# A change to a kernel

A Trainium2 kernel in Tile for eight cores. Each change is traced through the code before it is run; then its result is given, and at the end why.

## The inputs

From the reference program:

~~~python
kernel_name = 'mk_adaln_d1_jaxref_r8_2598e1'
~~~

The reference program's inputs, by name, type and shape, before any split over the cores:

~~~text
L0_attn_x: bfloat16 [16, 256, 256]
L0_attn_w0: bfloat16 [2, 128, 128]
L0_attn_w1: bfloat16 [2, 128, 128]
L0_attn_w2: bfloat16 [2, 128, 128]
L0_attn_W_qkv: bfloat16 [256, 768]
L0_attn_W_lr: bfloat16 [256, 6]
L0_attn_b_lr: bfloat16 [6]
L0_attn_W_proj: bfloat16 [256, 256]
L0_attn_onorm_w: bfloat16 [128]
L0_ffn_gate_w: bfloat16 [64, 256]
L0_ffn_w_gate: bfloat16 [64, 176, 256]
L0_ffn_w_up: bfloat16 [64, 176, 256]
L0_ffn_w_down: bfloat16 [64, 256, 176]
L0_ffn_sh_gate: bfloat16 [352, 256]
L0_ffn_sh_up: bfloat16 [352, 256]
L0_ffn_sh_down: bfloat16 [256, 352]
L0_c: bfloat16 [16, 256]
L0_wmod: bfloat16 [256, 1536]
~~~

## The kernel

This version passes the check below. Parts that the changes do not touch are left out, as marked.

~~~python
import concourse.bass as bass
from concourse import mybir
from concourse.libnrt import PhysicalAddress, get_dma_mask_from_physical, logical_to_physical_core_id
F32 = mybir.dt.float32
BF = mybir.dt.bfloat16
I32 = mybir.dt.int32
CUT = 32
NOV = 128 - CUT
ALU = mybir.AluOpType
ACT = mybir.ActivationFunctionType
AX = mybir.AxisListType
GROUPS = [list(range(8))]
NSA, NSB, NSC = 3.4375, -4.78125, 2.03125
LR0 = -4.600165843963623
KW, EW, DT, SW = 368, 992, 1984, 2240
MESH = ("core_a", "core_b", "hbm")
class Merge:
    def __init__(self):
        self.free, self.done, self.last, self.prev, self.slots = {}, {}, {}, {}, {}
    def tile(self, t, tag, bufs):
        h = self.slots.setdefault(tag, [])
        if len(h) >= bufs:
            self.prev[t.tensor.name] = h[-bufs]
        h.append(t.tensor.name)
    @staticmethod
    def cost(e, name, out, ins):
        n = out.free_size()
        for a in ins:
            n = max(n, a.free_size())
        if e == "PE":
            return max(0.03, out.free_size() / 1200.0)
        bf = all(a.dtype == BF for a in [out] + ins)
        if e == "Activation":
            return (0.053 if ins[0].space == "PSUM" else 0.1) + n * 0.00083 + (0.09 if len(ins) > 1 else 0)
        if e == "Pool":
            return 0.35 + 0.16 * n if name == "pow" else 0.08 + n * (0.0019 if bf else 0.0023)
        return 0.065 + n * (0.00055 if bf and name != "stt" else 0.00105)
    @staticmethod
    def span(a):
        row = 1
        for n in a.tensor.shape[1:]:
            row *= n
        if not isinstance(a.offset, int):
            return 0, row
        lo = a.offset % row
        return lo, lo + 1 + sum((n - 1) * st for st, n in a.ap[1:])
    def look(self, op):
        (eng, (out, ins), nm), a, k = op
        t = self.free.get(eng, 0.0)
        for x in ins:
            lo, hi = self.span(x)
            for (l, h, e), f in self.done.get(x.tensor.name, {}).items():
                if l < hi and lo < h:
                    lag = (0.0 if e == "PE" else 0.12) if e == eng else {"PE": 0.22, "Activation": 0.19, "Pool": 0.08}.get(e, 0.15)
                    t = max(t, f + lag)
# ... lines 56 to 63 left out
    def put(self, op):
        (eng, (out, ins), nm), a, k = op
        t, f = self.look(op)
        self.free[eng] = f
        lo, hi = self.span(out)
        d = self.done.setdefault(out.tensor.name, {})
        for key in [q for q in d if lo <= q[0] and q[1] <= hi]:
            del d[key]
        d[lo, hi, eng] = f
        for x in [out] + ins:
            self.last.setdefault(x.tensor.name, {})[self.span(x) + (eng,)] = f
        self.now = t
def input_shard_spec():
    return {
        "L0_attn_x": (MESH, None, None),
        "L0_c": (MESH, None),
    }
def kernel(tc, ins, outs):
    nc = tc.nc
    V, S, G, T, Y = nc.vector, nc.scalar, nc.gpsimd, nc.tensor, nc.sync
# ... lines 84 to 88 left out
    C = ctx.enter_context(tc.sbuf_pool(name="const", bufs=1))
    def ct(shape, dt, name):
        return C.tile(shape, dt, name=name, tag=name)
    xt = ct([128, 4, 256], BF, "xt")
    cT = ct([128, 2, 2], BF, "cT")
    EV = ctx.enter_context(tc.sbuf_pool(name="every", bufs=2))
    wmod = EV.tile([128, 2, 1536], BF, name="wmod", tag="ev", bufs=2)
    actx = ExitStack()
    W = actx.enter_context(tc.sbuf_pool(name="stage", bufs=1))
    def at(shape, dt, name, bufs=1):
        return W.tile(shape, dt, name=name, tag=name, bufs=bufs)
# ... lines 100 to 106 left out
    shn = W.tile([128, 2, 3, 256], BF, name="shn")
    shdn = W.tile([128, 2, 352], BF, name="shdn")
    wmv = ins["L0_wmod"][:, :].rearrange("(k p) m -> p k m", p=128)
    S.dma_start(out=cT[:, :, 0], in_=ins["L0_c"][0].rearrange("(k p) -> p k", p=128), allow_slow_non_contiguous=True)
    S.dma_start(out=wmod[:, :, 0:512], in_=wmv[:, :, 0:512])
# ... lines 112 to 119 left out
    def late_loads():
        Y.dma_start(out=wmod[:, :, 512:1536], in_=wmv[:, :, 512:1536])
        Y.dma_start(out=wp[:], in_=ins["L0_attn_W_proj"][:, :].rearrange("(h p) m -> p h m", p=128))
        Y.dma_start(out=onw[:], in_=ins["L0_attn_onorm_w"][:].unsqueeze(1), allow_slow_non_contiguous=True)
        Y.dma_start(out=gwn[:], in_=ins["L0_ffn_gate_w"][:, :])
        for j, src in enumerate(("L0_ffn_sh_gate", "L0_ffn_sh_up")):
            Y.dma_start(out=shn[:, j, 0:2], in_=ins[src][0:256, :].rearrange("(r p) d -> p r d", p=128))
            Y.dma_start(out=shn[0:96, j, 2], in_=ins[src][256:352, :])
        Y.dma_start(out=shdn[:], in_=ins["L0_ffn_sh_down"][:, :].rearrange("(h p) f -> p h f", p=128))
    MG = Merge()
# ... lines 130 to 133 left out
    ENG = {id(V): "DVE", id(S): "Activation", id(G): "Pool", id(T): "PE"}
    TYP = {"DVE": mybir.EngineType.DVE, "Activation": mybir.EngineType.Activation, "Pool": mybir.EngineType.Pool, "PE": mybir.EngineType.PE}
    def OP(fn, *a, **k):
        if fn is mm or fn == T.transpose:
            return ("PE", (a[0], [a[1], a[2]]), "mm"), (fn, a), k
        name = fn.__name__
        ins = [k[q] for q in ("in_", "in0", "in1", "in_to_replace", "in_values", "scale", "scalar", "scalar1") if q in k and hasattr(k[q], "tensor")]
        out = k["out"] if "out" in k else a[0]
        if k.get("op") is ALU.pow:
            name = "pow"
        if name == "scalar_tensor_tensor":
            name = "stt"
        return (ENG[id(fn.__self__)], (out, ins), name), (fn, a), k
    def issue(op):
        (_, (fn, a), k) = op
        fn(*a, **k)
    def run(g):
        for op in g:
            if callable(op):
                op()
            elif op is not None:
                issue(op)
    def merge(streams):
        live = [[g, pen, None, al] for g, pen, al in streams]
        while live:
            call = None
            with tc.manual_schedule(engines=set(TYP.values())):
                while live and call is None:
                    best = None
                    for st_ in list(live):
                        if st_[2] is None:
                            try:
                                st_[2] = next(st_[0])
                            except StopIteration:
                                live.remove(st_)
                                continue
                        if isinstance(st_[2], float):
                            st_[1], st_[2] = st_[2], None
                            again = True
                            continue
                        if st_[2] is None:
                            continue
                        if callable(st_[2]):
                            key = -1.0
                        else:
                            t0_, t1_ = MG.look(st_[2])
                            key = t0_ + st_[1] + (st_[3] * (t1_ - t0_) if len(st_) > 3 else 0.0)
                        if best is None or key < best[0]:
                            best = (key, st_)
                    if best is None:
                        continue
                    op, best[1][2] = best[1][2], None
                    if callable(op):
                        call = op
                    else:
                        MG.put(op)
                        issue(op)
            if call is not None:
                call()
# ... lines 193 to 210 left out
    def consts2():
        G.memset(bdo[:], 0.0)
        G.memset(bdo[0:64, 0:64], 1.0)
        G.memset(bdo[64:128, 64:128], 1.0)
        G.tensor_copy(out=bdof[:], in_=bdo[:])
    def consts3():
        G.memset(mLT[:], 1.0)
        G.affine_select(out=mLT[:], in_=mLT[:], compare_op=ALU.is_gt, fill=0.0, base=0, pattern=[[1, 128]], channel_multiplier=-1)
        G.memset(mBL[:], 0.0)
        G.memset(mBL[0:64, 64:128], 1.0)
        G.tensor_tensor(out=mLE[:], in0=bdo[:], in1=mBL[:], op=ALU.add)
        G.iota(out=iota[:], pattern=[[1, 32]], base=0, channel_multiplier=0, allow_small_or_imprecise_dtypes=True)
        G.memset(ltab[:], 0.0)
        for r in range(1, 8):
            G.memset(ltab[:, r, 0:r], 1.0)
# ... lines 226 to 234 left out
    K = actx.enter_context(tc.sbuf_pool(name="work", bufs=1))
    def wt(shape, dt, name, bufs=1):
        t = K.tile(shape, dt, name=name, tag=name, bufs=bufs)
        MG.tile(t[:], name, bufs)
        return t
    pctx = ExitStack()
    PS = pctx.enter_context(tc.psum_pool(name="psA", bufs=1))
    def pp(shape, dt, name, tag, bufs=1):
        t = PS.tile(shape, dt, name=name, tag=tag, bufs=bufs)
        MG.tile(t[:], "ps" + tag, bufs)
        return t
    def pG(name, h):
        return pp([128, 3, 128], F32, name, f"G{h}", 2)
    def pS(shape, dt, name):
        return pp(shape, dt, name, "S")
    def pO_(shape, dt, name):
        return pp(shape, dt, name, "O")
    def pC(shape, dt, name, h=0):
        return pp(shape, dt, name, f"C{h}")
    def mm(o, l, r, start=True, stop=True):
        T.matmul(o, l, r, start=start, stop=stop, skip_group_check=True)
    def modmm(j):
        pm = pO_([128, 512], F32, "pm")
        for q in range(2):
            for k in range(2):
                yield OP(mm, pm[:], csb[:, q, k, :], wmod[:, k, 512 * j:512 * j + 512], start=(q + k == 0), stop=(q + k == 2))
        yield OP(S.copy, out=modb[:, 2 * j:2 * j + 2, :].rearrange("p a b -> p (a b)"), in_=pm[:])
    def modclamp():
        yield OP(V.tensor_scalar, out=modb[:, 4], in0=modb[:, 4], scalar1=1.0, scalar2=None, op0=ALU.add)
        sgn = wt([128, 256], F32, "t0")
        for j in (2, 5):
            yield OP(V.tensor_scalar, out=sgn[:], in0=modb[:, j], scalar1=0.0, scalar2=2.0, op0=ALU.is_ge, op1=ALU.mult)
            yield OP(V.scalar_tensor_tensor, out=modb[:, j], in0=modb[:, j], scalar=-1.0, in1=modb[:, j], op0=ALU.mult, op1=ALU.max)
            yield OP(V.tensor_scalar, out=modb[:, j], in0=modb[:, j], scalar1=0.25, scalar2=None, op0=ALU.max)
            yield OP(V.scalar_tensor_tensor, out=modb[:, j], in0=sgn[:], scalar=-1.0, in1=modb[:, j], op0=ALU.add, op1=ALU.mult)
    def layernorm(src, sh, sc, out_ap, tag, lo=None, E=None):
        st = wt([128, 6], F32, "st", 2)
        yield OP(V.bn_stats, out=st[:], in_=src)
        mv = wt([128, 2], F32, "mv", 2)
        yield OP(V.bn_aggr, out=mv[:], in_=st[:])
        ve = wt([128, 1], F32, "ve", 2)
        yield OP(V.tensor_scalar, out=ve[:], in0=mv[:, 1:2], scalar1=1e-5, scalar2=None, op0=ALU.add)
        rs = wt([128, 1], F32, "rs", 2)
        yield OP(G.tensor_tensor, out=rs[:], in0=ve[:], in1=mhalf[:, 0:1], op=ALU.pow)
        z = wt([128, 256], F32, "z", 2)
        yield OP(V.tensor_scalar, out=z[:], in0=src, scalar1=mv[:, 0:1], scalar2=rs[:, 0:1], op0=ALU.subtract, op1=ALU.mult)
# ... lines 281 to 288 left out
    R = [wt([128, 2, 3, 128], BF, f"R{h}", bufs=3) for h in range(2)]
# ... lines 290 to 298 left out
        S.copy(out=wl2[:, k, :, 0:2], in_=wv[:, k, :, 0:3:2])
        S.copy(out=wl2[:, k, :, 2:3], in_=wv[:, k, :, 1:2])
# ... lines 301 to 304 left out
    mv = K.tile([128, 4, 2], F32, name="mv4", tag="mv4", bufs=1)
    pl4 = pO_([128, 4, 6], F32, "pl")
    def tileA(ci):
        z = wt([128, 256], F32, "z", 2)
        yield OP(V.scalar_tensor_tensor, out=z[:], in0=xt[:, ci], scalar=mv[:, ci, 0:1], in1=modb[:, 1], op0=ALU.subtract, op1=ALU.mult)
        h1 = wt([128, 256], BF, "h1", 2)
        yield OP(V.scalar_tensor_tensor, out=h1[:], in0=z[:], scalar=rs[:, ci:ci + 1], in1=modb[:, 0], op0=ALU.mult, op1=ALU.add)
        pt = pC([128, 2, 128], BF, "pt")
        for k in range(2):
            yield OP(T.transpose, pt[:, k], h1[:, 128 * k:128 * k + 128], idb[:])
        yield OP(S.copy, out=h1T[:, :, 128 * ci:128 * ci + 128], in_=pt[:])
        for k in range(2):
            yield OP(mm, pl4[:, ci], h1T[:, k, 128 * ci:128 * ci + 128], wl2[:, k].rearrange("p h i -> p (h i)"), start=(k == 0), stop=(k == 1))
    st = K.tile([128, 4, 6], F32, name="st4", tag="st4", bufs=1)
    ve = wt([128, 4], F32, "ve4")
    with tc.high_priority(40000), tc.manual_schedule(engines=set(TYP.values())):
        cs = ct([128, 2, 2], F32, "cs")
        S.activation(out=cs[:], in_=cT[:], func=ACT.Sigmoid)
        cf = ct([128, 2, 2], F32, "cf")
        V.tensor_tensor(out=cf[:], in0=cs[:], in1=cT[:], op=ALU.mult)
        chl = [ct([128, 2, 2], BF, "chi"), ct([128, 2, 2], BF, "clo")]
        V.tensor_copy(out=chl[0][:], in_=cf[:])
        V.tensor_tensor(out=chl[1][:], in0=cf[:], in1=chl[0][:], op=ALU.subtract)
        csb = K.tile([128, 2, 2, 128], BF, name="csb", tag="csb", bufs=1)
# ... lines 329 to 339 left out
        V.tensor_scalar(out=ve[:], in0=mv[:, :, 1], scalar1=1e-5, scalar2=None, op0=ALU.add)
        G.tensor_tensor(out=rs[:], in0=ve[:], in1=mhalf[:, 0:4], op=ALU.pow)
        S.copy(out=modb[:, 0], in_=pm[:, 0:256])
        V.tensor_scalar(out=modb[:, 1], in0=pm[:, 256:512], scalar1=1.0, scalar2=None, op0=ALU.add)
# ... lines 344 to 352 left out
        V.tensor_scalar(out=bI[:], in0=idb[:], scalar1=NSB, scalar2=None, op0=ALU.mult)
    def pro():
        for ci in range(1, 4):
            yield from tileA(ci)
        yield OP(V.tensor_tensor, out=lr[:].rearrange("p c h i -> p c (h i)"), in0=pl4[:], in1=bl2[:].rearrange("p h i -> p (h i)").unsqueeze(1).to_broadcast([128, 4, 6]), op=ALU.add)
        while "sg" not in flags:
            yield None
        lrf = lr[:].rearrange("p a b c -> p (a b c)")
        yield OP(S.activation, out=lrf, in_=lrf, func=ACT.Softplus)
        flags.add("sp")
        yield OP(S.activation, out=warm[:], in_=cs[:, 0, 0:1], func=ACT.Sigmoid)
        for h in range(2):
            yield from norms0(h)
            flags.add(("N", h))
        pgw = pO_([128, 2, 64], BF, "pgw")
        for k in range(2):
            yield OP(T.transpose, pgw[:, k], gwn[:, 128 * k:128 * k + 128], idb[0:64, 0:64])
        yield OP(V.tensor_copy, out=gwT[:], in_=pgw[:])
        yield OP(V.tensor_scalar, out=wp[:], in0=wp[:], scalar1=onw[:, 0:1], scalar2=None, op0=ALU.mult)
        flags.add("pl")
        yield OP(V.tensor_copy, out=lrow[:], in_=ltab[:].rearrange("p a b -> p (a b)")[:, bass.ds(pid * 8, 8)])
# ... lines 374 to 376 left out
    def stageB(ci):
        qkvT[ci] = at([128, 6, 128], BF, "qkvT", 4)
        qkn[ci] = at([128, 6, 128], BF, "qkn", 2)
        LL[ci] = at([128, 2, 3, 128], BF, "LL", 2)
        Kst[ci] = Kbuf[ci % 2]
        sg = wt([128, 6, 128], F32, "sgq")
        qk = qkn[ci]
        n = wt([128, 4], F32, "qn", 2)
        for a, b in ((0, 4), (4, 6)):
            pq = pS([128, b - a, 128], F32, f"pq{a}")
            for k in range(2):
                yield OP(mm, pq[:].rearrange("p a b -> p (a b)"), h1T[:, k, 128 * ci:128 * ci + 128], wqkv[:, k, 128 * a:128 * b], start=(k == 0), stop=(k == 1))
            yield OP(S.activation, out=sg[:, a:b], in_=pq[:], func=ACT.Sigmoid)
            if ci == 0 and a:
                flags.add("sg")
            yield OP(V.tensor_tensor, out=sg[:, 0:4] if a == 0 else qk[:, 4:6], in0=pq[:], in1=sg[:, a:b], op=ALU.mult)
            if a == 0:
                sq = wt([128, 4, 128], F32, "sqq")
                yield OP((V if ci == 0 else G).tensor_tensor, out=sq[:], in0=sg[:, 0:4], in1=sg[:, 0:4], op=ALU.mult)
                yield OP(V.reduce_sum, out=n[:], in_=sq[:], axis=AX.X)
                yield OP(G.tensor_tensor, out=n[:], in0=n[:], in1=half[:, 0:4], op=ALU.pow)
        yield OP(V.tensor_scalar, out=n[:], in0=n[:], scalar1=1e-5, scalar2=None, op0=ALU.add)
        yield OP(V.reciprocal, out=n[:], in_=n[:])
        yield OP(V.tensor_tensor, out=qk[:, 0:4], in0=sg[:, 0:4], in1=n[:].unsqueeze(2).to_broadcast([128, 4, 128]), op=ALU.mult)
        pt = pS([128, 6, 128], BF, "pt6")
        for j in range(6):
            yield OP(T.transpose, pt[:, j], qk[:, j], idb[:])
        yield OP(S.copy, out=qkvT[ci][:], in_=pt[:])
        flags.add(("Q", ci))
        pg = pS([128, 4, 128], F32, "pgs")
        for j in range(4):
            yield OP(mm, pg[:, j], qkvT[ci][:, 2 + j], qkvT[ci][:, 2 + j])
        for b in range(2):
            sl = slice(64 * b, 64 * b + 64)
            yield OP(S.copy, out=Kst[ci][sl, :, 0:2, sl], in_=pg[sl, 0:2, sl].unsqueeze(2).to_broadcast([64, 2, 2, 64]))
            yield OP(S.copy, out=Kst[ci][sl, :, 2, sl], in_=pg[sl, 2:4, sl])
    def stageB2(ci):
        for h in range(2):
            dg = wt([128, 3, 128], BF, "dg")
            yield OP(G.tensor_tensor, out=dg[:], in0=idb[:].unsqueeze(1).to_broadcast([128, 3, 128]),
                            in1=lr[:, ci, h].unsqueeze(2).to_broadcast([128, 3, 128]), op=ALU.mult)
            pll = pS([128, 3, 128], F32, "pll")
            yield OP(mm, pll[:].rearrange("p a b -> p (a b)"), bdo[:], dg[:].rearrange("p a b -> p (a b)"))
            for j in range(3):
                yield OP(S.activation, out=LL[ci][:, h, j], in_=pll[:, j], func=ACT.Copy, scale=lr[:, ci, h, j:j + 1])
    consts2()
    late_loads()
    consts3()
    def norms(h, Rt, scl):
        sq = wt([128, 2, 3, 128], BF, f"sqn{h}")
        yield OP(V.tensor_tensor, out=sq[:], in0=Rt[:], in1=Rt[:], op=ALU.mult)
        pn = pC([128, 4], F32, "pn", h)
        for i in range(2):
            for b in range(2):
                yield OP(mm, pn[:, 2 * i + b:2 * i + b + 1], sq[:, b, i, :], ones[:, 0:1])
        n6 = wt([128, 6], F32, f"nn6{h}")
        yield OP(V.reduce_sum, out=n6[:, 4:6], in_=sq[:, :, 2], axis=AX.X)
# ... lines 434 to 436 left out
            yield OP(V.tensor_tensor, out=n6[:, 0:4], in0=pn[:], in1=scl, op=ALU.mult)
        n6b = wt([128, 6], F32, f"nn6b{h}")
        yield OP(G.tensor_tensor, out=n6b[:], in0=n6[:], in1=half[:, 0:6], op=ALU.pow)
        return n6b
    w0n = ct([128, 2, 6], F32, "w0n")
    iw0n = ct([128, 2, 6], F32, "iw0n")
    def norms0(h):
        n6 = yield from norms(h, R[h], None)
        yield OP(V.tensor_scalar, out=w0n[:, h], in0=n6[:], scalar1=1e-30, scalar2=None, op0=ALU.max)
        yield OP(V.reciprocal, out=iw0n[:, h], in_=w0n[:, h])
    def flat(ap):
        return ap.rearrange("p a b -> p (a b)")
    def cp(dst, src, sc=None):
        if sc is None:
            yield OP(S.copy, out=dst, in_=src)
        else:
            yield OP(S.activation, out=dst, in_=src, func=ACT.Copy, scale=sc)
    def gate(h, ci, R):
        pg = pG("pg", h)
        for i in range(2):
            for b in range(2):
                yield OP(mm, pg[:, i, 64 * b:64 * b + 64], R[:, b, i], qkvT[ci][:, 2 + h, 64 * b:64 * b + 64])
        return pg
    def step(ci, h, R, sig, pg):
        vT = qkvT[ci][:, 4 + h]
        if sig is not None:
            vs = wt([128, 128], BF, f"vTs{h}")
            yield OP(V.tensor_tensor, out=vs[:].rearrange("p (b c) -> p b c", b=2), in0=vT.rearrange("p (b c) -> p b c", b=2),
                     in1=sig["s"][:, 4:6].unsqueeze(2).to_broadcast([128, 2, 64]), op=ALU.mult)
# ... lines 466 to 470 left out
        if sig is None:
            yield OP(S.activation, out=s[:], in_=pg[:, 0], func=ACT.Sigmoid)
            yield OP(V.tensor_copy, out=gh[:], in_=pg[:, 0:2])
        else:
            for b in range(2):
                yield OP(S.activation, out=s[:, 64 * b:64 * b + 64], in_=pg[:, 0, 64 * b:64 * b + 64], func=ACT.Sigmoid, scale=sig["s"][:, b:b + 1])
            yield OP(V.tensor_tensor, out=gh[:].rearrange("p i (b c) -> p (i b) c", b=2), in0=pg[:, 0:2].rearrange("p i (b c) -> p (i b) c", b=2),
                     in1=sig["s"][:, 0:4].unsqueeze(2).to_broadcast([128, 4, 64]), op=ALU.mult)
        dhh = wt([128, 128], BF, f"dhh{h}")
        yield OP(V.tensor_tensor, out=dhh[:], in0=pg[:, 2], in1=gh[:, 1], op=ALU.mult)
        sgm = wt([128, 128], BF, f"sgm{h}")
        yield OP(V.tensor_tensor, out=sgm[:], in0=gh[:, 0], in1=s[:], op=ALU.mult)
        T3 = wt([128, 3, 128], BF, f"T3{h}")
        u = wt([128, 128], BF, f"u{h}")
        yield OP(V.scalar_tensor_tensor, out=u[:], in0=s[:], scalar=-1.0, in1=sgm[:], op0=ALU.add, op1=ALU.mult)
        yield OP(V.tensor_tensor, out=T3[:, 1], in0=pg[:, 2], in1=sgm[:], op=ALU.mult)
        yield OP(V.tensor_tensor, out=u[:], in0=s[:], in1=u[:], op=ALU.subtract)
        yield OP(V.tensor_tensor, out=T3[:, 2], in0=sgm[:], in1=gh[:, 1], op=ALU.mult)
        yield OP(V.tensor_tensor, out=T3[:, 0], in0=dhh[:], in1=u[:], op=ALU.mult)
# ... lines 490 to 496 left out
        for j in (1, 2, 0):
            yield OP(mm, pGr[:, j], T3[:, j], T3[:, j])
        while ("B", ci) not in flags or ("N", h) not in flags:
            yield None
        Kd = wt([128, 3, 128], BF, f"Kd{h}")
        yield OP(V.tensor_tensor, out=Kd[:], in0=pGr[:], in1=LL[ci][:, h], op=ALU.mult)
        pr = wt([128, 3, 128], BF, f"pr{h}")
        yield OP(V.tensor_tensor, out=pr[:], in0=Kd[:], in1=Kst[ci][:, h], op=ALU.mult)
        ptr = pC([128, 8], F32, "ptr", h)
        for j in range(3):
            yield OP(mm, ptr[:, j:j + 1], pr[:, j], ones[:, 0:1])
        tr = wt([128, 3], F32, f"tr{h}")
        yield OP(V.tensor_copy, out=tr[:], in_=ptr[:, 0:3])
# ... lines 510 to 516 left out
        yield OP(V.tensor_scalar, out=n3[:], in0=ptr[:, 4:7], scalar1=0.0, scalar2=None, op0=ALU.max)
        n3b = wt([128, 3], F32, f"n3b{h}")
        yield OP(G.tensor_tensor, out=n3b[:], in0=n3[:], in1=half[:, 0:3], op=ALU.pow)
        pM = pG("pM", h)
        for j in range(3):
            yield OP(mm, pM[:, j], kv[j], ku[j])
        pN = pC([128, 3, 128], BF, "pN", h)
        for j in (2, 0, 1):
            yield OP(T.transpose, pN[:, j], (T3 if j == 2 else Ts)[:, j], idb[:])
        dn = wt([128, 3, 128], BF, f"dn{h}")
        yield OP(V.tensor_scalar, out=n3b[:], in0=n3b[:], scalar1=1e-7, scalar2=None, op0=ALU.add)
        inv = wt([128, 3], F32, f"inv{h}")
        yield OP(V.reciprocal, out=inv[:], in_=n3b[:])
        i2 = wt([128, 3], F32, f"i2{h}")
        yield OP(V.tensor_tensor, out=i2[:], in0=inv[:], in1=inv[:], op=ALU.mult)
        MT = wt([128, 3, 128], BF, f"MT{h}")
        cM = wt([128, 3, 128], BF, f"cM{h}")
        yield OP(V.scalar_tensor_tensor, out=cM[:], in0=pM[:], scalar=NSC, in1=i2[:].unsqueeze(2).to_broadcast([128, 3, 128]), op0=ALU.mult, op1=ALU.mult)
        for j in range(3):
            yield OP(S.activation, out=MT[:, j], in_=pMT[:, j], func=ACT.Copy, scale=i2[:, j:j + 1])
        for j in range(3):
            yield OP(S.activation, out=dn[:, j], in_=pN[:, j], func=ACT.Copy, scale=lr[:, ci, h, j:j + 1])
        pP = pG("pP", h)
        yield OP(mm, flat(pP[:]), idb[:], aI[:, 0:384], start=True, stop=False)
        for j in range(3):
            yield OP(mm, pP[:, j], MT[:, j], bI[:], start=False, stop=False)
            yield OP(mm, pP[:, j], MT[:, j], cM[:, j], start=False, stop=True)
        Pm = wt([128, 3, 128], BF, f"Pm{h}")
        yield from cp(Pm[:], pP[:])
        if sig is not None:
            R1s = wt([128, 2, 128], BF, f"R1s{h}")
            yield OP(G.tensor_tensor, out=R1s[:], in0=R[:, :, 2], in1=sig["s"][:, 4:6].unsqueeze(2).to_broadcast([128, 2, 128]), op=ALU.mult)
            sig["sq"] = wt([128, 4], F32, f"sqs{h}", bufs=2)
            yield OP(G.tensor_tensor, out=sig["sq"][:], in0=sig["s"][:, 0:4], in1=sig["s"][:, 0:4], op=ALU.mult)
            sig["iw0s"] = wt([128, 6], F32, f"iw0ss{h}", bufs=2)
            yield OP(G.tensor_tensor, out=sig["iw0s"][:, 0:4], in0=iw0n[:, h, 0:4], in1=sig["inv"][:, 0:4], op=ALU.mult)
            yield OP(G.tensor_copy, out=sig["iw0s"][:, 4:6], in_=iw0n[:, h, 4:6])
        pL = pG("pL", h)
        for j in range(3):
            yield OP(mm, pL[:, j], Pm[:, j], MT[:, j])
        L1 = wt([128, 3, 128], BF, f"T3{h}")
        yield from cp(L1[:], pL[:])
        pNT = pG("pNT", h)
        for j in range(3):
            yield OP(mm, pNT[:, j], Pm[:, j], L1[:, j])
        NT = wt([128, 3, 128], BF, f"Kd{h}")
        yield from cp(NT[:], pNT[:], NSC)
        def vfill(p, l):
            yield OP(mm, flat(p[:, 0:2]), l, flat(dn[:, 0:2]), start=True, stop=False)
            yield OP(mm, p[:, 2], l, qkn[ci][:, 4 + h], start=False, stop=False)
        Vv = [dn[:, 0], dn[:, 1], qkn[ci][:, 4 + h]]
        Uu = [qkn[ci][:, 2 + h], qkn[ci][:, 2 + h], dn[:, 2]]
        pW = pG("pW", h)
        yield from vfill(pW, bI[:])
        for j in range(3):
            yield OP(mm, pW[:, j], NT[:, j], Vv[j], start=False)
        W1 = wt([128, 3, 128], BF, f"cM{h}")
        yield from cp(W1[:], pW[:], 1.0 / NSC)
        pTV = pG("pTV", h)
        yield from vfill(pTV, aI[:, 0:128])
        pPU = pG("pPU", h)
        for j in range(3):
            yield OP(mm, pPU[:, j], Pm[:, j], Uu[j])
        PU = wt([128, 3, 128], BF, f"pr{h}")
        yield OP(V.tensor_tensor, out=PU[:], in0=pPU[:], in1=inv[:].unsqueeze(2).to_broadcast([128, 3, 128]), op=ALU.mult)
        for j in range(3):
            yield OP(mm, pTV[:, j], NT[:, j], W1[:, j], start=False)
        TV = wt([128, 3, 128], BF, f"MT{h}")
        yield from cp(TV[:], pTV[:])
        Rn = wt([128, 2, 3, 128], BF, f"R{h}", bufs=3)
        for b in range(2):
            pX = pG("pX", h)
            yield OP(mm, flat(pX[:, 0:2]), idb[:], flat(R[:, b, 0:2]), start=True, stop=False)
            yield OP(mm, pX[:, 2], idb[:], R[:, b, 2] if sig is None else R1s[:, b], start=False, stop=False)
            sl = slice(64 * b, 64 * b + 64)
            for j in range(3):
                l, r = (PU, TV) if j < 2 else (TV, PU)
                yield OP(mm, pX[:, j], l[sl, j], r[sl, j], start=False)
            if b == 0:
                yield OP(S.copy, out=Rn[:, b], in_=pX[:])
            else:
                yield OP(V.tensor_copy, out=Rn[:, b], in_=pX[:])
        pgn = None
        if ci < 3 and ("B", ci + 1) in flags:
            pgn = yield from gate(h, ci + 1, Rn)
        n6 = yield from norms(h, Rn, None if sig is None else sig["sq"][:])
        isn = wt([128, 6], F32, f"invs{h}", bufs=2)
        yield OP(V.scalar_tensor_tensor, out=isn[:], in0=n6[:], scalar=1e-5, in1=iw0n[:, h] if sig is None else sig["iw0s"][:], op0=ALU.add, op1=ALU.mult)
        sn = wt([128, 6], F32, f"sig{h}", bufs=4)
        yield OP(V.reciprocal, out=sn[:], in_=isn[:])
# ... lines 607 to 609 left out
        if ci < 3:
            while ("B", ci + 1) not in flags:
                yield None
            if pgn is None:
                pgn = yield from gate(h, ci + 1, Rn)
        return Rn, nw, pgn
    posm = ct([128, 4, 64], BF, "posm")
    wq = ct([128, 4, 64], BF, "wq")
    def perm_out(ap):
        return ap.rearrange("t (p r i) -> t r p i", p=4, r=8)
    def nat_in(ap):
        return ap.rearrange("t (r p i) -> t r p i", r=8, p=4)
    def onehot(E, q, ci):
        return OP(E.tensor_tensor, out=Sgs[q][:, ci], in0=posm[:, ci, 8 * q:8 * q + 8].unsqueeze(2).to_broadcast([128, 8, 32]),
                  in1=iota[:].unsqueeze(1).to_broadcast([128, 8, 32]), op=ALU.is_equal)
    def counts():
        pc = pS([128, 320], F32, "pc")
        for cj in range(4):
            yield OP(mm, pc[:, 0:64], ones[:], sel[:, cj], start=(cj == 0), stop=(cj == 3))
        yield OP(V.tensor_copy, out=cnt[:], in_=pc[:, 0:64])
        for cj in range(4):
            yield OP(mm, pc[0:1, 64 + 64 * cj:128 + 64 * cj], ones[:, 0:1], sel[:, cj])
        states["pc"] = pc
    def opath(ci, R, sig):
        E = V if ci == 3 else G
        s = wt([128, 2, 128], BF, "os")
        gh = wt([128, 2, 2, 128], BF, "ogh")
        sT = wt([128, 2, 128], BF, "osT")
        po = pO_([128, 2, 2, 128], F32, "po")
# ... lines 639 to 642 left out
        for h in range(2):
            yield OP(V.tensor_tensor, out=gh[:, h].rearrange("p i (b c) -> p (i b) c", b=2), in0=po[:, h].rearrange("p i (b c) -> p (i b) c", b=2),
                            in1=sig[h]["s"][:, 0:4].unsqueeze(2).to_broadcast([128, 4, 64]), op=ALU.mult)
        yield OP(S.activation, out=s[:], in_=gh[:, :, 0], func=ACT.Sigmoid)
        if ci == 3:
            flags.add("s3")
        yield OP(V.tensor_tensor, out=sT[:], in0=gh[:, :, 0], in1=gh[:, :, 1], op=ALU.mult)
        yield OP(V.tensor_tensor, out=sT[:], in0=sT[:], in1=s[:], op=ALU.mult)
# ... lines 651 to 654 left out
        w1 = wt([128, 2, 2, 128], BF, "w1nat")
        yield OP(S.copy, out=w1[:], in_=pw[:])
        po2 = pO_([128, 2, 128], F32, "po2")
        for h in range(2):
# ... lines 659 to 665 left out
        yield OP(V.tensor_tensor, out=osq[:], in0=oT[:], in1=oT[:], op=ALU.mult)
# ... lines 667 to 670 left out
        yield OP(V.tensor_scalar, out=rs[:], in0=pms[:], scalar1=1.0 / 128, scalar2=1e-5, op0=ALU.mult, op1=ALU.add)
        yield OP(G.tensor_tensor, out=rs[:], in0=rs[:], in1=mhalf[:, 0:2], op=ALU.pow)
# ... lines 673 to 675 left out
        t0 = wt([128, 256], F32, "t0")
        yield OP(S.activation, out=t0[:], in_=pa[:, 0], func=ACT.Copy, scale=rs[:, 0:1])
        yield OP(V.scalar_tensor_tensor, out=t0[:], in0=pa[:, 1], scalar=rs[:, 1:2], in1=t0[:], op0=ALU.mult, op1=ALU.add)
        yield OP(E.tensor_tensor, out=t0[:], in0=t0[:], in1=modb[:, 2], op=ALU.mult)
        yield OP(E.tensor_tensor, out=x1[:, ci], in0=t0[:], in1=xt[:, ci], op=ALU.add)
# ... lines 681 to 686 left out
        yield OP(V.tensor_copy, out=h2T[:, :, 128 * ci:128 * ci + 128], in_=pt[:, 0:2])
        loT = wt([128, 2, 128], BF, "loT")
        yield OP(S.copy, out=loT[:], in_=pt[:, 2:4])
        pl = pO_([128, 64], F32, "plg")
        for k in range(2):
# ... lines 692 to 694 left out
        yield OP(V.tensor_copy, out=lg[:, ci], in_=pl[:])
        yield OP(V.max, out=mx[:, ci], in_=lg[:, ci])
# ... lines 697 to 699 left out
        yield OP(V.tensor_copy, out=m6[:, 0:6], in_=mx[:, ci, 0:6])
        yield OP(V.tensor_copy, out=m6[:, 6:7], in_=mx[:, ci, 0:1])
        yield OP(V.tensor_copy, out=m6[:, 7:8], in_=mx[:, ci, 0:1])
        rep = wt([128, 64], F32, "rep")
        yield OP(V.match_replace, out=rep[:], in_to_replace=m6[:], in_values=lg[:, ci], imm_value=-3.0e38)
        yield OP(V.tensor_tensor, out=sel[:, ci], in0=rep[:], in1=lg[:, ci], op=ALU.not_equal)
# ... lines 706 to 710 left out
        yield OP(V.scalar_tensor_tensor, out=posf[:], in0=ppo[:], scalar=1.0, in1=sel[:, ci], op0=ALU.add, op1=ALU.mult)
        yield OP(V.tensor_scalar, out=perm_out(posm[:, ci]), in0=nat_in(posf[:]), scalar1=-1.0, scalar2=None, op0=ALU.add)
# ... lines 713 to 717 left out
    def load_pair(p):
        wgn = at([128, 2, 256], BF, "wgn", 2)
        wun = at([128, 2, 256], BF, "wun", 2)
        wgt = at([48, 2, 256], BF, "wgt", 2)
        wut = at([48, 2, 256], BF, "wut", 2)
        wdn = at([128, 2, 2, 176], BF, "wdn", 2)
        es = bass.ds(pidy * 8 + 2 * p, 2)
        for src, full, tail in (("L0_ffn_w_gate", wgn, wgt), ("L0_ffn_w_up", wun, wut)):
            Y.dma_start(out=full[:], in_=ins[src][es, 0:128, :].rearrange("e f d -> f e d"))
            Y.dma_start(out=tail[:], in_=ins[src][es, 128:176, :].rearrange("e f d -> f e d"))
        for h in range(2):
            Y.dma_start(out=wdn[:, h], in_=ins["L0_ffn_w_down"][es, 128 * h:128 * h + 128, :].rearrange("e p f -> p e f"))
        wl[p] = (wgn, wun, wgt, wut, wdn)
    def prep_pair(p, pp_):
        wgn, wun, wgt, wut, wdn = wl[p]
        stg = C.tile([128, SW], BF, name=f"stg{p}", tag="stg", bufs=4)
        yield OP(G.memset, stg[:, DT:DT + 256], 0.0)
        for i in range(2):
            for k in range(2):
                yield OP(G.memset, stg[:, EW * i + KW * k + 304:EW * i + KW * k + 320], 0.0)
        for i in range(2):
            e = i
            ea = stg[:, EW * i:EW * i + EW]
            pe = pp_([128, 960], BF, "pe")
            for k in range(2):
                ks = slice(128 * k, 128 * k + 128)
                b0 = 352 * k
                yield OP(T.transpose, pe[:, b0:b0 + 128], wgn[:, e, ks], idb[:])
                yield OP(T.transpose, pe[:, b0 + 128:b0 + 256], wun[:, e, ks], idb[:])
                t0, t1 = (wgt, wut) if i == 0 else (wut, wgt)
                yield OP(T.transpose, pe[:, b0 + 256:b0 + 304], t0[:, e, ks], idb[0:48, 0:48])
                yield OP(T.transpose, pe[:, b0 + 304:b0 + 352], t1[:, e, ks], idb[0:48, 0:48])
                yield OP(T.transpose, pe[:, 704 + 128 * k:832 + 128 * k], wdn[:, k, e, 0:128], idb[:])
            cpy = S.copy
            yield OP(cpy, out=ea[:, 0:2 * KW].rearrange("p (k f) -> p k f", k=2)[:, :, 0:304], in_=pe[:, 0:704].rearrange("p (k f) -> p k f", k=2)[:, :, 0:304])
            yield OP(cpy, out=ea[:, 0:2 * KW].rearrange("p (k f) -> p k f", k=2)[:, :, 320:368], in_=pe[:, 0:704].rearrange("p (k f) -> p k f", k=2)[:, :, 304:352])
            yield OP(cpy, out=ea[:, 2 * KW:EW], in_=pe[:, 704:960])
            pdt = pp_([128, 256], BF, "pdt")
            for k in range(2):
                yield OP(T.transpose, pdt[64 * i:64 * i + 48, 128 * k:128 * k + 128], wdn[:, k, e, 128:176], idb[:])
            yield OP(S.copy, out=stg[64 * i:64 * i + 48, DT:DT + 256], in_=pdt[64 * i:64 * i + 48, :])
        stgs[p] = stg
    stgs = {}
    def bcast(p, pool, tag, bufs):
        every[p] = pool.tile([128, 8, SW], BF, name=f"every{p}", tag=tag, bufs=bufs)
        with tc.collective(replica_groups=GROUPS, shared_outs=[every[p][:]], sems=1) as cc:
            (recv,) = cc.sems
            inc = cc.remote_dma_broadcast_einops(every[p][:], stgs[p][:], remote_sem=recv, repeat="R p f -> S p R f")
            cc.wait_inc(recv, inc, acquire=[every[p][:]])
    def prep_shared():
        for j in range(2):
            pe = pS([128, 704], BF, "psh")
            for k in range(2):
                for r in range(3):
                    n = 128 if r < 2 else 96
                    yield OP(T.transpose, pe[:, 352 * k + 128 * r:352 * k + 128 * r + n], shn[0:n, j, r, 128 * k:128 * k + 128], idb[0:n, 0:n])
            yield OP(V.tensor_copy, out=shT[:, j].rearrange("p a b -> p (a b)"), in_=pe[:])
        pe = pS([128, 3, 256], BF, "pshd")
        for r in range(3):
            n = 128 if r < 2 else 96
            for k in range(2):
                yield OP(T.transpose, pe[0:n, r, 128 * k:128 * k + 128], shdn[:, k, 128 * r:128 * r + n], idb[:])
        yield OP(V.tensor_copy, out=shdT[:, 0:2], in_=pe[:, 0:2])
        yield OP(V.tensor_copy, out=shdT[0:96, 2], in_=pe[0:96, 2])
    load_pair(0)
    load_pair(1)
    def chain(h):
        R_, sig = R[h], None
        while ("Q", 0) not in flags:
            yield None
        pg = yield from gate(h, 0, R_)
        for ci in range(4):
            while ci == 3 and ("O", 0) not in flags:
                yield None
            R_, sig, pg = yield from step(ci, h, R_, sig, pg)
    def outs_():
        while "pl" not in flags:
            yield None
        yield from modmm(1)
        yield from modmm(2)
        yield from modclamp()
        yield 0.335
        yield from prep_pair(0, pO_)
        yield lambda: (load_pair(2), bcast(0, EV, "ev", 2))
        for ci in range(4):
            while ("X", ci, 0) not in flags or ("X", ci, 1) not in flags:
                yield None
            yield -0.004
            yield from opath(ci, [states[ci, 0][0], states[ci, 1][0]], [states[ci, 0][1], states[ci, 1][1]])
            flags.add(("O", ci))
            if ci < 3:
                for q in range(2):
                    yield onehot(V, q, ci)
            yield 0.335
            if ci == 0:
                yield from prep_pair(1, pO_)
                yield lambda: (load_pair(3), bcast(1, EV, "ev", 2))
    def exps(cis):
        for ci in cis:
            yield OP(G.tensor_scalar, out=nmx[:, ci:ci + 1], in0=mx[:, ci, 0:1], scalar1=-1.0, scalar2=None, op0=ALU.mult)
            yield OP(S.activation, out=ex[:, ci], in_=lg[:, ci], func=ACT.Exp, bias=nmx[:, ci:ci + 1], accum_out=Z[:, ci:ci + 1])
    def feed():
        yield 0.0
        yield from stageB(0)
        while "sp" not in flags:
            yield None
        yield from stageB2(0)
        flags.add(("B", 0))
        for ci in range(1, 4):
            while ci > 1 and (("X", ci - 2, 0) not in flags or ("X", ci - 2, 1) not in flags):
                yield None
            yield -0.031
            yield from stageB(ci)
            yield from stageB2(ci)
            flags.add(("B", ci))
        yield 0.335
        yield from prep_shared()
        yield from prep_pair(2, pS)
        while ("X", 3, 1) not in flags:
            yield None
        yield from prep_pair(3, pS)
        while ("O", 2) not in flags or "s3" not in flags:
            yield None
        yield from exps(range(3))
        while "lg3" not in flags:
            yield None
        yield from exps([3])
        yield OP(S.activation, out=warm[:], in_=Z[:, 3:4], func=ACT.Silu)
    nmx, Z, sm = (ct([128, 4], F32, n) for n in ("nmx", "Z", "sm"))
    ex, gpos = (ct([128, 4, 64], F32, n) for n in ("ex", "gpos"))
    cnt = ct([128, 64], F32, "cnt")
    cmi = ct([1, 1], I32, "cmi")
    Sgs = [C.tile([128, 4, 8, 32], BF, name=f"Sg{q}", tag="Sg", bufs=2) for q in range(2)]
    with tc.high_priority(20000):
        merge([(pro(), 0.076, 0.0), (chain(0), 0.0, 0.343), (chain(1), 0.0, 0.343), (outs_(), -0.017, 0.351), (feed(), 0.35, 0.526)])
    call = ct([128, 8, 64], F32, "call")
    with tc.collective(replica_groups=GROUPS, shared_outs=[call[:]], sems=1) as cc:
        (recv,) = cc.sems
        inc = cc.remote_dma_broadcast_einops(call[:], cnt[:], remote_sem=recv, repeat="R p f -> S p R f")
        cc.wait_inc(recv, inc, acquire=[call[:]])
    for q in range(2):
        issue(onehot(V, q, 3))
    gp = pO_([128, 4, 64], F32, "gp")
    for ci in range(4):
        for cj in range(4):
            mm(gp[:, ci], (mLT if cj == ci else mLE if cj < ci else mBL)[:], sel[:, cj], start=(cj == 0), stop=(cj == 3))
    V.tensor_copy(out=gpos[:], in_=gp[:])
    V.reduce_max(out=cmi[:], in_=states["pc"][0:1, 64:320], axis=AX.X)
    pctx.close()
    actx.close()
    MP = ctx.enter_context(tc.sbuf_pool(name="moe", bufs=1, reuse_waits="tile"))
    def mt(shape, dt, name):
        return MP.tile(shape, dt, name=name, tag=name)
    def mw(shape, dt, name, bufs=2):
        return MP.tile(shape, dt, name=name, tag=name, bufs=bufs)
    bcast(2, MP, "ev2", 1)
    PM = ctx.enter_context(tc.psum_pool(name="psM", bufs=1, reuse_waits="tile"))
    y0 = PM.tile([128, 2, 256], F32, name="y0", tag="y0", bufs=1)
    y1 = PM.tile([128, 2, 256], F32, name="y1", tag="y1", bufs=1)
    yy = [y0, y1]
    def pB(shape, dt, name):
        return PM.tile(shape, dt, name=name, tag="B", bufs=6)
# ... lines 880 to 884 left out
    def softmax():
        G.tensor_tensor(out=ex[:], in0=ex[:], in1=sel[:], op=ALU.mult)
        V.reduce_sum(out=sm[:], in_=ex[:], axis=AX.X)
        V.scalar_tensor_tensor(out=sm[:], in0=Z[:], scalar=1e-20, in1=sm[:], op0=ALU.mult, op1=ALU.add)
        V.reciprocal(out=sm[:], in_=sm[:])
    def capacity():
        t8 = mt([128, 8, 64], F32, "t8")
        G.tensor_tensor(out=t8[:], in0=call[:], in1=lrow[:].unsqueeze(2).to_broadcast([128, 8, 64]), op=ALU.mult)
        V.reduce_sum(out=base[:], in_=t8[:].rearrange("p r e -> p e r"), axis=AX.X)
    def capacity2():
        G.tensor_tensor(out=gpos[:], in0=gpos[:], in1=base[:].unsqueeze(1).to_broadcast([128, 4, 64]), op=ALU.add)
        V.scalar_tensor_tensor(out=ex[:], in0=gpos[:], scalar=768.0, in1=ex[:], op0=ALU.is_lt, op1=ALU.mult)
        for ci in range(4):
            S.activation(out=perm_out(wq[:, ci]), in_=nat_in(ex[:, ci]), func=ACT.Copy, scale=sm[:, ci:ci + 1])
    hsT = mt([128, 3, 512], BF, "hsT")
    def shared_up(r):
        n = 128 if r < 2 else 96
        ps = [pB([128, 512], F32, f"pgm{j}") for j in range(2)]
        for j in range(2):
            for k in range(2):
                mm(ps[j][0:n], shT[:, j, k, 128 * r:128 * r + n], h2T[:, k, :], start=(k == 0), stop=(k == 1))
        sl = mw([128, 512], BF, "shs")
        S.activation(out=sl[0:n], in_=ps[0][0:n], func=ACT.Silu)
        V.tensor_tensor(out=hsT[0:n, r], in0=ps[1][0:n], in1=sl[0:n], op=ALU.mult)
    def shared_down():
        for ci in range(4):
            for r in range(3):
                n = 128 if r < 2 else 96
                mm(yy[ci // 2][:, ci % 2], hsT[0:n, r, 128 * ci:128 * ci + 128], shdT[0:n, r, :],
                   start=(ci % 2 == 0 and r == 0), stop=False)
    def moeA(gp_):
        if gp_ < 2:
            Sg = Sgs[gp_]
        else:
            Sg = C.tile([128, 4, 8, 32], BF, name="Sg", tag="Sg", bufs=2)
# ... lines 920 to 922 left out
        for hf in range(2):
            for c2 in range(2):
                px = pB([128, 2, 256], F32, "px")
                for q in range(2):
                    ci = 2 * c2 + q
                    mm(px[:, q], h2[:, ci, 128 * hf:128 * hf + 128], Sg[:, ci].rearrange("t e s -> t (e s)"))
                (S.copy if hf == 0 or (gp_ < 2 and c2 == 1) else V.tensor_copy)(out=xg[:, hf, 2 * c2:2 * c2 + 2], in_=px[:])
        for g in (2 * gp_, 2 * gp_ + 1):
            st[g] = dict(xg=xg, Sg=Sg, o=128 * (g % 2))
    def moeT(g):
        d = st[g]
        o = 4 * (g % 2)
        Sw = mw([128, 4, 4, 32], BF, "Sw", 2)
        G.tensor_tensor(out=Sw[:], in0=d["Sg"][:, :, o:o + 4, :], in1=wq[:, :, 4 * g:4 * g + 4].unsqueeze(3).to_broadcast([128, 4, 4, 32]), op=ALU.mult)
        ST = mw([128, 4, 128], BF, "ST", 4)
        ps = pB([128, 4, 128], BF, "pst")
        for ci in range(4):
            T.transpose(ps[:, ci], Sw[:, ci].rearrange("t e s -> t (e s)"), idb[:])
        V.tensor_copy(out=ST[:], in_=ps[:])
        d["ST"] = ST
    def wcols(g, j):
        Rk, i = 2 * (g % 4) + j // 2, j % 2
        return every[g // 4][:, Rk, EW * i:EW * i + EW]
# ... lines 946 to 967 left out
    def downs(g, ci, o):
        d = st[g]
        for kk in range(2):
            for j in range(4):
                if kk == 0:
                    mm(o[32 * j:32 * j + 32], d["hT0"][:, j, 32 * ci:32 * ci + 32], wcols(g, j)[:, 2 * KW:EW], start=True, stop=False)
                else:
                    mm(o[32 * j:32 * j + 32], d["ht"][:, j, 32 * ci:32 * ci + 32], every[g // 4][:, 2 * (g % 4) + j // 2, DT:DT + 256], start=False, stop=True)
    def combine(g, ci, Og):
        mm(yy[ci // 2][:, ci % 2], st[g]["ST"][:, ci, :], Og, start=False, stop=(g == 15))
    def moeC(g):
        Og = mw([128, 4, 256], BF, "Og", 2)
        for c2 in range(2):
            pO = pB([128, 2, 256], F32, "pO")
            for q in range(2):
                downs(g, 2 * c2 + q, pO[:, q])
            (S.copy if c2 == 0 else V.tensor_copy)(out=Og[:, 2 * c2:2 * c2 + 2], in_=pO[:])
        for ci in range(4):
            combine(g, ci, Og[:, ci, :])
# ... lines 987 to 999 left out
    def overflow():
# ... lines 1001 to 1017 left out
        ids = MP.tile([1, 64], I32, name="ids", tag="shs", bufs=2)
# ... lines 1019 to 1029 left out
    def one_expert(e, posn, wqn, io):
        xa = C.tile([128, SW], BF, name="xa", tag="stg", bufs=4)
        xb = C.tile([128, SW], BF, name="xb", tag="stg", bufs=4)
# ... lines 1033 to 1073 left out
        STe = MP.tile([128, 4, 128], BF, name="xST", tag="shs", bufs=2)
# ... lines 1075 to 1099 left out
    fall = EV.tile([128, 4, 7, 256], BF, name="fall", tag="ev", bufs=2)
    def finish(ci):
        tmp = mw([128, 256], F32, "tmp", 2)
        V.tensor_tensor(out=tmp[:], in0=yy[ci // 2][:, ci % 2], in1=modb[:, 5], op=ALU.mult)
        V.tensor_tensor(out=fin[:, ci], in0=tmp[:], in1=x1[:, ci], op=ALU.add)
# ... lines 1105 to 1114 left out
    def store(ci):
        for b in range(2):
            e = Y if ci % 2 == 0 and ci < 2 or ci == 2 and b == 0 or ci == 3 and b == 1 else S
            e.dma_start(out=ov[b, :, 1:8, ci], in_=fall[64 * b:64 * b + 64, ci])
    def store_own(lo, hi):
        for b in range(2):
            G.dma_start(out=ov[b, :, 0, lo:hi], in_=fin[64 * b:64 * b + 64, lo:hi])
# ... lines 1122 to 1142 left out
~~~

## The check

Each version is built for the chip and then run in the instruction-level simulator with its race detector on. The run must end, and the outputs must be finite and agree with the reference within bounds. A version can fail by a data race, a semaphore race, a deadlock, NaN or inf, wrong values, a read of memory that it has not written, or a refusal by the build. The simulator fills memory that was never written with NaN and refuses most reads of bytes that still belong to an earlier tile. Tile gives a tile its slot at its first write; tiles of one tag take their slots in the order in which the code first writes them, while other ready work may be reordered; a deadlock over slots is found when the kernel is built. The race detector takes semaphore waits and drains, with what follows from them, as order. Queue order serves between TensorE's matmuls and transposes, except in the row-tile case below; on another engine it does not order a compute instruction's write after an earlier compute instruction's read, whatever the distance. It also counts as data races, when nothing orders them, two engines on one PSUM bank and 32-partition quadrant, reads included; two matmuls from different row tiles of one tiling mode into one bank and quadrant; and two Pool instructions in which different Q7 cores both read or both write the same 16 partitions, the cores being counted from each operand's start partition. A wait on an engine's compute instruction covers its earlier compute instructions. Most reads of SBUF or PSUM bytes last written under another tensor's name are refused, padding included.

## Change 1, to the kernel above

~~~diff
--- before.py
+++ after.py
@@ -40,7 +40,7 @@
         row = 1
         for n in a.tensor.shape[1:]:
             row *= n
-        if not isinstance(a.offset, int):
+        if a.space == "PSUM" or not isinstance(a.offset, int):
             return 0, row
         lo = a.offset % row
         return lo, lo + 1 + sum((n - 1) * st for st, n in a.ap[1:])
@@ -446,11 +446,14 @@
         yield OP(V.reciprocal, out=iw0n[:, h], in_=w0n[:, h])
     def flat(ap):
         return ap.rearrange("p a b -> p (a b)")
+    JS = (2, 0, 1)
     def cp(dst, src, sc=None):
         if sc is None:
-            yield OP(S.copy, out=dst, in_=src)
+            yield OP(V.tensor_copy, out=dst[:, 2], in_=src[:, 2])
+            yield OP(S.copy, out=dst[:, 0:2], in_=src[:, 0:2])
         else:
-            yield OP(S.activation, out=dst, in_=src, func=ACT.Copy, scale=sc)
+            yield OP(V.tensor_scalar, out=dst[:, 2], in0=src[:, 2], scalar1=sc, scalar2=None, op0=ALU.mult)
+            yield OP(S.activation, out=dst[:, 0:2], in_=src[:, 0:2], func=ACT.Copy, scale=sc)
     def gate(h, ci, R):
         pg = pG("pg", h)
         for i in range(2):
@@ -532,13 +535,13 @@
         MT = wt([128, 3, 128], BF, f"MT{h}")
         cM = wt([128, 3, 128], BF, f"cM{h}")
         yield OP(V.scalar_tensor_tensor, out=cM[:], in0=pM[:], scalar=NSC, in1=i2[:].unsqueeze(2).to_broadcast([128, 3, 128]), op0=ALU.mult, op1=ALU.mult)
-        for j in range(3):
+        for j in JS:
             yield OP(S.activation, out=MT[:, j], in_=pMT[:, j], func=ACT.Copy, scale=i2[:, j:j + 1])
-        for j in range(3):
+        for j in JS:
             yield OP(S.activation, out=dn[:, j], in_=pN[:, j], func=ACT.Copy, scale=lr[:, ci, h, j:j + 1])
         pP = pG("pP", h)
         yield OP(mm, flat(pP[:]), idb[:], aI[:, 0:384], start=True, stop=False)
-        for j in range(3):
+        for j in JS:
             yield OP(mm, pP[:, j], MT[:, j], bI[:], start=False, stop=False)
             yield OP(mm, pP[:, j], MT[:, j], cM[:, j], start=False, stop=True)
         Pm = wt([128, 3, 128], BF, f"Pm{h}")
@@ -552,12 +555,12 @@
             yield OP(G.tensor_tensor, out=sig["iw0s"][:, 0:4], in0=iw0n[:, h, 0:4], in1=sig["inv"][:, 0:4], op=ALU.mult)
             yield OP(G.tensor_copy, out=sig["iw0s"][:, 4:6], in_=iw0n[:, h, 4:6])
         pL = pG("pL", h)
-        for j in range(3):
+        for j in JS:
             yield OP(mm, pL[:, j], Pm[:, j], MT[:, j])
         L1 = wt([128, 3, 128], BF, f"T3{h}")
         yield from cp(L1[:], pL[:])
         pNT = pG("pNT", h)
-        for j in range(3):
+        for j in JS:
             yield OP(mm, pNT[:, j], Pm[:, j], L1[:, j])
         NT = wt([128, 3, 128], BF, f"Kd{h}")
         yield from cp(NT[:], pNT[:], NSC)
@@ -568,18 +571,18 @@
         Uu = [qkn[ci][:, 2 + h], qkn[ci][:, 2 + h], dn[:, 2]]
         pW = pG("pW", h)
         yield from vfill(pW, bI[:])
-        for j in range(3):
+        for j in JS:
             yield OP(mm, pW[:, j], NT[:, j], Vv[j], start=False)
         W1 = wt([128, 3, 128], BF, f"cM{h}")
         yield from cp(W1[:], pW[:], 1.0 / NSC)
         pTV = pG("pTV", h)
         yield from vfill(pTV, aI[:, 0:128])
         pPU = pG("pPU", h)
-        for j in range(3):
+        for j in JS:
             yield OP(mm, pPU[:, j], Pm[:, j], Uu[j])
         PU = wt([128, 3, 128], BF, f"pr{h}")
         yield OP(V.tensor_tensor, out=PU[:], in0=pPU[:], in1=inv[:].unsqueeze(2).to_broadcast([128, 3, 128]), op=ALU.mult)
-        for j in range(3):
+        for j in JS:
             yield OP(mm, pTV[:, j], NT[:, j], W1[:, j], start=False)
         TV = wt([128, 3, 128], BF, f"MT{h}")
         yield from cp(TV[:], pTV[:])
@@ -589,7 +592,7 @@
             yield OP(mm, flat(pX[:, 0:2]), idb[:], flat(R[:, b, 0:2]), start=True, stop=False)
             yield OP(mm, pX[:, 2], idb[:], R[:, b, 2] if sig is None else R1s[:, b], start=False, stop=False)
             sl = slice(64 * b, 64 * b + 64)
-            for j in range(3):
+            for j in JS:
                 l, r = (PU, TV) if j < 2 else (TV, PU)
                 yield OP(mm, pX[:, j], l[sl, j], r[sl, j], start=False)
             if b == 0:
@@ -623,7 +626,7 @@
         return OP(E.tensor_tensor, out=Sgs[q][:, ci], in0=posm[:, ci, 8 * q:8 * q + 8].unsqueeze(2).to_broadcast([128, 8, 32]),
                   in1=iota[:].unsqueeze(1).to_broadcast([128, 8, 32]), op=ALU.is_equal)
     def counts():
-        pc = pS([128, 320], F32, "pc")
+        pc = pC([128, 320], F32, "pc", 1)
         for cj in range(4):
             yield OP(mm, pc[:, 0:64], ones[:], sel[:, cj], start=(cj == 0), stop=(cj == 3))
         yield OP(V.tensor_copy, out=cnt[:], in_=pc[:, 0:64])
@@ -796,7 +799,7 @@
         yield from modmm(1)
         yield from modmm(2)
         yield from modclamp()
-        yield 0.335
+        yield 0.288
         yield from prep_pair(0, pO_)
         yield lambda: (load_pair(2), bcast(0, EV, "ev", 2))
         for ci in range(4):
@@ -808,7 +811,7 @@
             if ci < 3:
                 for q in range(2):
                     yield onehot(V, q, ci)
-            yield 0.335
+            yield 0.288
             if ci == 0:
                 yield from prep_pair(1, pO_)
                 yield lambda: (load_pair(3), bcast(1, EV, "ev", 2))
@@ -826,11 +829,11 @@
         for ci in range(1, 4):
             while ci > 1 and (("X", ci - 2, 0) not in flags or ("X", ci - 2, 1) not in flags):
                 yield None
-            yield -0.031
+            yield 0.029
             yield from stageB(ci)
             yield from stageB2(ci)
             flags.add(("B", ci))
-        yield 0.335
+        yield 0.288
         yield from prep_shared()
         yield from prep_pair(2, pS)
         while ("X", 3, 1) not in flags:
@@ -849,7 +852,7 @@
     cmi = ct([1, 1], I32, "cmi")
     Sgs = [C.tile([128, 4, 8, 32], BF, name=f"Sg{q}", tag="Sg", bufs=2) for q in range(2)]
     with tc.high_priority(20000):
-        merge([(pro(), 0.076, 0.0), (chain(0), 0.0, 0.343), (chain(1), 0.0, 0.343), (outs_(), -0.017, 0.351), (feed(), 0.35, 0.526)])
+        merge([(pro(), 0.164, 0.0), (chain(0), 0.0, 0.34), (chain(1), 0.0, 0.34), (outs_(), -0.036, 0.29), (feed(), 0.35, 0.264)])
     call = ct([128, 8, 64], F32, "call")
     with tc.collective(replica_groups=GROUPS, shared_outs=[call[:]], sems=1) as cc:
         (recv,) = cc.sems
~~~

### Trace

1. The diff, in order.
   - `span`: for a PSUM operand it returns the whole row `0, row`. This is a Python planning model only.
   - `JS = (2, 0, 1)` is new. `cp` becomes two instructions: VectorE on block 2, then ScalarE on blocks 0:2, reading one PSUM tile of tag G0 or G1.
   - The loops for `MT`, `dn`, `pP`, `pL`, `pNT`, `pW`, `pPU`, `pTV` and `pX` run in order 2, 0, 1.
   - `counts`: `pc` moves from tag S to tag C1.
   - Penalties change: 0.335 to 0.288 (three places), -0.031 to 0.029, and the stream weights in `merge`.

2. `span`. Is `a.space` a valid attribute? `cost` already evaluates `ins[0].space == "PSUM"` on the same kind of operand. `look` is partly left out, but its printed loop uses only `lo, hi`. In `put`, `out` of a PSUM matmul now gets the key (0, row, eng), and each later write by the same engine replaces it. Only modelled times move. No instruction takes an operand from here.

3. `cp`, shapes. The printed calls are `Pm[:]/pP[:]`, `L1[:]/pL[:]`, `NT[:]/pNT[:]`, `W1[:]/pW[:]` and `TV[:]/pTV[:]`. Each is [128, 3, 128], so `dst[:, 2]` is [128, 128] and `dst[:, 0:2]` is [128, 2, 128]; together they cover all three blocks. The scales are the floats `NSC` and `1.0 / NSC`, legal as immediates. VectorE reads F32 PSUM and writes BF SBUF, with one tensor input. `OP` finds `out`, and `in_` or `in0`; a float `scalar1` has no `tensor` and is skipped.

4. `cp`, bank. A G tile is 3*128*4 = 1536 bytes in one 2 KiB bank, so VectorE and ScalarE now both read the same bank in all four quadrants. Can they overlap? The check counts reads too, and the Trainium skill's PSUM page says two reading engines on one bank and quadrant collide. The semaphores here are Tile's: it orders any same-bank pair of two engines within a tensor. `src[:, 2]` and `src[:, 0:2]` are one tensor, so the ScalarE instruction waits for the VectorE one. The split gains less overlap than it seems to, but it is ordered.

5. `cp`, destinations. The two writes fill disjoint bytes of one SBUF tile. The first write, which takes the slot, is now VectorE's. The tags have one buffer, so the old readers matter:
   - `L1` takes tag T3; the last printed reader of `T3` is `T.transpose, pN[:, j], (T3 if j == 2 ...`, earlier in the code.
   - `NT` takes Kd, read by `pr`, also earlier; lines 510 to 516 are left out but precede it as well.
   - `W1` takes cM, read by the `pP` matmuls.
   - `TV` takes MT, read by the `pP` and `pL` matmuls.

   Each release precedes in the same generator, so no reader stands behind the new writer.

6. Reordered `MT`, `dn` and `pP`. All three `MT` blocks are written before `pP` is used, and `dn` before `vfill`. For `pP`, the first matmul has `start=True` over all 384 columns and clears the bank's bits, then sets those columns. Trips j = 2, 0, 1 each add two products with `start=False`. No later start clears the bank, so addition order between disjoint columns is immaterial.

7. `pL`, `pNT` and `pPU` use the default `start=True` per block. Trip j = 2 writes columns 256:384. Trip j = 0 clears the bits of the whole bank but leaves data, and trip 1 does likewise. Nothing accumulates later into those tiles, so all three blocks keep their products.

8. `pW` and `pTV`. `vfill` starts on columns 0:256, then writes 256:384 with `start=False` where the bits are clear, so it overwrites. Then j = 2 adds onto block 2, and 0 and 1 onto theirs. Between `vfill` on `pTV` and its accumulation, `pPU` issues starts. Tag G has `bufs=2`; pW, pTV and pPU follow each other, and pPU takes pW's slot after `W1` has read it. pTV sits in the other bank, out of reach of pPU's clear.

9. `pX`. For b = 0 only rows 0:64 are used as a K=64 tile, for b = 1 only 64:128; each b has its own `pX` slot. The full 128-row `idb` matmuls are of another tiling mode. Order 2, 0, 1 brings no second row tile into either bank.

10. `pc` in C1. [128, 320] F32 is 1280 bytes, inside one bank. The tags total G0 2 + G1 2 + S + O + C0 + C1 = 8 banks, unchanged. Its contents are read after the merge by `V.reduce_max(out=cmi[:], in_=states["pc"][0:1, 64:320]`. Would a later C1 tile be ordered ahead of that read and wait for ever? Printed C1 users are `norms`, `ptr` and `pN` of chain 1, plus `norms0(1)`. `counts` needs `sel` for all four chunks, and `sel[:, 3]` comes from `opath(3)`, which starts after ("X", 3, 1). In step 3 the last printed C1 tile is `pn`, read by the `n6` operation before `isn`; the step then returns. The call of `counts` and some PSUM tiles of `opath` are left out; the printed ones (`po`, `po2`, `plg`) use tag O.

11. What the move leaves in S. `prep_pair(3, pS)` in `feed` starts after ("X", 3, 1), near `opath(3)`. With `pc` in S, a `pe` or `pdt` issued after it would have had to wait for a read placed after the merge. In C1 that coupling is gone, so S is now used by `feed` alone among the printed streams. The region read, 64:320 of partition 0, is written by the four M=1 matmuls into `pc` itself.

12. New interleavings from the penalties. All new values are floats, as `isinstance(st_[2], float)` requires. Tags shared between streams, among them:
    - C0/C1 by `pro` and the chains: the chain waits on ("N", h) before `Kd` and `ptr`, after `norms0(h)` has ended.
    - O by `pro` and `outs_`: `outs_` waits for "pl", set after `gwT` was copied out of `pgw`.
    - `stg` has 4 buffers for 4 pairs, so its order does not matter.

13. Could `feed` reach `wl[2]` or `wl[3]` before loading? `prep_pair(2)` follows `stageB(3)`, which needs both X flags of chunk 1. `load_pair(2)` follows `prep_pair(0)`, ready from "pl" onward. `prep_pair(3)` needs ("X", 3, 1); chunk 3 of a chain needs ("O", 0), and `prep_pair(1)` follows that with a penalty now smaller. A whole step of chain 3 separates them, so the loads should come first. This rests on modelled times rather than a flag.

14. Weighing. No printed line leads to a fault. The riskiest new access is the pair of reads by VectorE and ScalarE of one G bank in `cp`; it is closed because both `src` slices belong to one tensor and Tile orders such pairs. The next risks are `pc` living in C1 to the end, closed as far as printed by chain 1 having finished, and the shifted schedule of step 13. The forecast is that the version passes.

Verdict before the run: it passes the check (chance of passing: 86 in 100).

### Result

The version passed the check.

## Why change 1 passed

A near version deadlocked:

~~~text
concourse.bass_interp.DeadlockException: Deadlock detected!
Tile pdt_2464 (needed by I-2472, InstMatmult from kernel.py::149) is waiting for a slot of tag 'S' of pool 'psA' (bufs=1); all of that tag's slots are held by pc_2467.
Tile Sg_3031 (needed by I-3032, InstTensorTensor from kernel.py::923) is waiting for a slot of tag 'Sg' (without tag= or offset=, a tile's tag is its name) of pool 'const' (bufs=2); all of that tag's slots are held by Sg0_313, Sg1_314.
If the tiles on a line above must be live at the same time, raise bufs= for their tag or give some of them another tag.
[cut]
~~~

From that version to this one:

~~~diff
--- before.py
+++ after.py
@@ -41,5 +41,5 @@
         for n in a.tensor.shape[1:]:
             row *= n
-        if not isinstance(a.offset, int):
+        if a.space == "PSUM" or not isinstance(a.offset, int):
             return 0, row
         lo = a.offset % row
@@ -627,5 +627,5 @@
                   in1=iota[:].unsqueeze(1).to_broadcast([128, 8, 32]), op=ALU.is_equal)
     def counts():
-        pc = pS([128, 320], F32, "pc")
+        pc = pC([128, 320], F32, "pc", 1)
         for cj in range(4):
             yield OP(mm, pc[:, 0:64], ones[:], sel[:, cj], start=(cj == 0), stop=(cj == 3))
@@ -800,5 +800,5 @@
         yield from modmm(2)
         yield from modclamp()
-        yield 0.196
+        yield 0.288
         yield from prep_pair(0, pO_)
         yield lambda: (load_pair(2), bcast(0, EV, "ev", 2))
@@ -812,5 +812,5 @@
                 for q in range(2):
                     yield onehot(V, q, ci)
-            yield 0.196
+            yield 0.288
             if ci == 0:
                 yield from prep_pair(1, pO_)
@@ -830,9 +830,9 @@
             while ci > 1 and (("X", ci - 2, 0) not in flags or ("X", ci - 2, 1) not in flags):
                 yield None
-            yield -0.031
+            yield 0.029
             yield from stageB(ci)
             yield from stageB2(ci)
             flags.add(("B", ci))
-        yield 0.196
+        yield 0.288
         yield from prep_shared()
         yield from prep_pair(2, pS)
@@ -853,5 +853,5 @@
     Sgs = [C.tile([128, 4, 8, 32], BF, name=f"Sg{q}", tag="Sg", bufs=2) for q in range(2)]
     with tc.high_priority(20000):
-        merge([(pro(), 0.179, 0.0), (chain(0), 0.0, 0.343), (chain(1), 0.0, 0.343), (outs_(), -0.036, 0.356), (feed(), 0.35, 0.498)])
+        merge([(pro(), 0.164, 0.0), (chain(0), 0.0, 0.34), (chain(1), 0.0, 0.34), (outs_(), -0.036, 0.29), (feed(), 0.35, 0.264)])
     call = ct([128, 8, 64], F32, "call")
     with tc.collective(replica_groups=GROUPS, shared_outs=[call[:]], sems=1) as cc:
~~~

The place most easily broken is the slot that `pc` holds to the end. `counts` fills it, and its last reader, `V.reduce_max(out=cmi[:], in_=states["pc"][0:1, 64:320], axis=AX.X)`, is written after `merge`. Any tile of the same one-slot tag whose first write is issued after `pc` but inside `merge` must wait for that later read.

The near version kept `pc = pS(...)`. Its message names this: a `pdt` tile waits for tag S of psA, "all of that tag's slots are held by pc_2467". `pdt` comes from `prep_pair(p, pS)` in `feed`, which may run beside `opath(3)`, so modelled times decided which came first. The second line of the message, `Sg_3031` held by `Sg0_313, Sg1_314`, is likely the other side of the same stop: `Sg0` and `Sg1` are read in `moeA`, after the merge.

Here `pc = pC([128, 320], F32, "pc", 1)` takes tag C1. The printed C1 users are `pn`, `ptr` and `pN` of chain 1 and of `norms0(1)`, all issued before `opath(3)` passes ("X", 3, 1), provided that flag is set after the step's last C1 tile; the line that sets it is left out. No printed line takes C1 after that, whatever the penalties. The message shows `pc` holding the only slot of S; that a slot frees only after its tile's last access is how Tile releases tiles. The penalties differ too; which edit alone suffices was not run.

On a chip. No chip run of this version is shown, and a pass in the simulator leaves that open.

The trace in hindsight. The forecast was right. Steps 10 and 11 decided it: `pc` in C1 follows chain 1's last printed C1 tile, and S is left to `feed`. They rest partly on left-out lines: the call of `counts`, part of `norms` and `opath`, and where ("X", 3, 1) is set.

Step 13's "chain 3" should read chunk 3, since the chains are 0 and 1. Recounted: 3·128·4 = 1536 bytes, 320·4 = 1280 bytes, 2+2+1+1+1+1 = 8 banks.

The simulator pass settles the two-engine read in step 4 and the reordered matmuls of steps 6 to 9 for the simulator only. Step 13's doubt about load order is settled for this schedule, since the build gave a program that ran.

To carry over. When a hand-merged schedule holds a one-slot PSUM tile, check that no other stream can first-write a tile of that tag before the holder's own instructions in the merge are all issued; a change of penalties alone may alter that order.
